# A change to a kernel

A Trainium2 kernel in Tile for eight cores. Each change is traced through the code before it is run; then its result is given, and at the end why.

## The inputs

From the reference program:

~~~python
kernel_name = 'mk_decoder_postln_d1_seqx_r8_51a411'
~~~

The reference program's inputs, by name, type and shape, before any split over the cores:

~~~text
x: bfloat16 [4, 256, 256]
ctx_512: bfloat16 [4, 256, 64]
L0_attn_Wq: bfloat16 [256, 256]
L0_attn_Wk: bfloat16 [256, 64]
L0_attn_Wv: bfloat16 [256, 64]
L0_attn_Wo: bfloat16 [256, 256]
L0_xattn_W0: bfloat16 [8, 64, 32]
L0_xattn_a_self0: bfloat16 [8, 32]
L0_xattn_a_neigh0: bfloat16 [8, 32]
L0_xattn_b0: bfloat16 [8, 32]
L0_xattn_W1: bfloat16 [8, 256, 32]
L0_xattn_a_self1: bfloat16 [8, 32]
L0_xattn_a_neigh1: bfloat16 [8, 32]
L0_xattn_b1: bfloat16 [8, 32]
L0_ffn_gate_w: bfloat16 [256, 8]
L0_ffn_gate_b: bfloat16 [8]
L0_ffn_w1: bfloat16 [8, 256, 1024]
L0_ffn_b1: bfloat16 [8, 1024]
L0_ffn_w2: bfloat16 [8, 1024, 256]
L0_ffn_b2: bfloat16 [8, 256]
~~~

## The kernel

This version passes the check below.

~~~python
import numpy as np
import concourse.bass as bass
from concourse import mybir
from concourse.kernels.custom_comms.operand import DstId, remote_transfer
from concourse.libnrt import PhysicalAddress, get_dma_mask_from_physical, logical_to_physical_core_id
BF = mybir.dt.bfloat16
F32 = mybir.dt.float32
F32R = mybir.dt.float32r
U32 = mybir.dt.uint32
I32 = mybir.dt.int32
ACT = mybir.ActivationFunctionType
ALU = mybir.AluOpType
AX = mybir.AxisListType
ENG = mybir.EngineType
G8 = [list(range(8))]
ISQ = float(1.0 / np.sqrt(np.float32(8.0)))
def input_shard_spec():
    return {
        "x": (("core_a", "core_b"), None, None),
        "ctx_512": (("core_a", "core_b"), None, None),
    }
def _tables():
    theta = (1.0 / 10000.0 ** (2.0 * np.arange(4, dtype=np.float32) / 8)).astype(np.float32)
    ang = np.arange(256, dtype=np.float32)[:, None] * theta[None, :]
    cos, sin = np.cos(ang).astype(np.float32), np.sin(ang).astype(np.float32)
    pair = (np.arange(128) % 8) // 2
    sign = np.where(np.arange(128) % 2 == 0, -1.0, 1.0).astype(np.float32)
    ck, sk = cos.T[pair], sin.T[pair] * sign[:, None]
    rope = np.concatenate([ck, sk], 1)
    row = np.arange(128)
    maskj = (((row % 32) // 8)[:, None] == np.arange(4)[None, :]).astype(np.float32)
    iota = np.broadcast_to(np.arange(8, dtype=np.float32)[None], (128, 8))
    heads = ((row // 8)[:, None] == (row // 8)[None, :]).astype(np.float32)
    grp = ((row[:, None] // 4) == np.arange(8)[None, :]).astype(np.float32)
    rep = ((row[:, None] % 4) == np.arange(4)[None, :]).astype(np.float32)
    hmask = np.concatenate([((row // 32)[:, None] + 4 * kb == np.arange(8)[None, :]) for kb in range(2)], 1).astype(np.float32)
    misc = np.concatenate([maskj, iota, heads, grp, rep, hmask], 1)
    causal, bias = [], []
    for r in range(2):
        causal.append((row[:, None] <= (2 * np.arange(64) + r)[None, :]).astype(np.float32))
        bias.append(np.where(np.arange(256)[None, :] <= (2 * row + r)[:, None], 0.0, -1.0e30).astype(np.float32))
    sel = np.zeros((16, 8, 128), np.float32)
    for h in range(8):
        sel[8 + h, h] = 1.0
    c = np.ascontiguousarray
    return c(rope), c(misc), c(np.stack(causal)), c(np.stack(bias)), sel.reshape(16, 1024)
def _route(arm, rank, sender=None):
    def phys_of(r):
        return logical_to_physical_core_id(arm.logical - arm.logical % 8 + r, arm.node_id_4, trn_type="TRN2")
    phys = phys_of(rank)
    mask = get_dma_mask_from_physical(arm.pa.phys if sender is None else phys_of(sender), phys)
    pa = PhysicalAddress.from_phys(phys)
    return DstId(rid=pa.rid, pnc=pa.pnc), [e for e in range(16) if mask >> e & 1]
def _mask(engines):
    return sum(1 << e for e in engines)
def kernel(tc, ins, outs):
    nc = tc.nc
    out = outs[0]
    rope_np, misc_np, causal_np, bias_np, sel_np = _tables()
    rope_t = nc.inline_tensor(rope_np, name="tab_rope")
    misc_t = nc.inline_tensor(misc_np, name="tab_misc")
    causal_t = nc.inline_tensor(causal_np, name="tab_causal")
    bias_t = nc.inline_tensor(bias_np, name="tab_bias")
    sel_t = nc.inline_tensor(sel_np, name="tab_sel")
    with (
        tc.tile_pool(name="sb", bufs=1) as sb,
        tc.tile_pool(name="wk", bufs=3) as wk,
        tc.tile_pool(name="ps_sc", bufs=4, space=bass.MemoryType.PSUM) as ps_sc,
        tc.tile_pool(name="ps_mm", bufs=2, space=bass.MemoryType.PSUM) as ps_mm,
        tc.tile_pool(name="ps_pv", bufs=2, space=bass.MemoryType.PSUM) as ps_pv,
        tc.manual_schedule(),
    ):
        def sct(name):
            return ps_sc.tile([128, 512], F32, name=name, tag="sc")
        def mmt(name):
            return ps_mm.tile([128, 512], F32, name=name, tag="mm")
        def pvt(name):
            return ps_pv.tile([128, 512], F32, name=name, tag="pv")
        wz = sb.tile([128, 512], BF, name="wz")
        nc.vector.memset(wz[:], 0.0)
        identf = sb.tile([128, 128], F32, name="identf")
        nc.gpsimd.memset(identf[:], 0.0)
        nc.gpsimd.affine_select(out=identf[:], in_=identf[:], compare_op=ALU.not_equal, fill=1.0, base=0, pattern=[[-1, 128]], channel_multiplier=1)
        ident = sb.tile([128, 128], BF, name="ident")
        nc.gpsimd.tensor_copy(ident[:], identf[:])
        def busy(dst, n, w=512):
            for _ in range(n):
                nc.tensor.matmul(dst[:, 0:w], lhsT=wz[:, 0:128], rhs=wz[:, 0:w], start=True, stop=True)
        busy(pvt("warm"), 7)
        x_sb = sb.tile([128, 2, 256], BF, name="x_sb")
        nc.sync.dma_start(out=x_sb[:], in_=ins["x"][0].rearrange("(t p) d -> p t d", p=128))
        wkk = sb.tile([128, 2, 64], BF, name="wkk")
        nc.scalar.dma_start(out=wkk[:], in_=ins["L0_attn_Wk"].rearrange("(k p) n -> p k n", p=128))
        wq = sb.tile([128, 2, 256], BF, name="wq")
        nc.scalar.dma_start(out=wq[:], in_=ins["L0_attn_Wq"].rearrange("(k p) n -> p k n", p=128))
        rope = sb.tile([128, 2, 256], F32, name="rope")
        nc.sync.dma_start(out=rope[:], in_=rope_t[:, :].rearrange("p (s n) -> p s n", s=2))
        misc = sb.tile([128, misc_np.shape[1]], F32, name="misc")
        nc.scalar.dma_start(out=misc[:], in_=misc_t[:, :])
        maskj = misc[:, 0:4]
        iota8 = misc[:, 4:12]
        heads = misc[:, 12:140]
        grp8 = misc[0:32, 140:148]
        rep4 = misc[0:32, 148:152]
        hmask = misc[:, 152:168].rearrange("p (b h) -> p b h", b=2)
        wv = sb.tile([128, 2, 64], BF, name="wv")
        nc.scalar.dma_start(out=wv[:], in_=ins["L0_attn_Wv"].rearrange("(k p) n -> p k n", p=128))
        pe_par = nc.tensor.snap(nc.tensor.partition_id() % 2)
        dve_par = nc.vector.snap(nc.vector.partition_id() % 2)
        sp_par = nc.sync.snap(nc.sync.partition_id() % 2)
        pool_par = nc.gpsimd.snap(nc.gpsimd.partition_id() % 2)
        pool_opar = nc.gpsimd.snap(1 - pool_par)
        cmask = sb.tile([128, 64], F32, name="cmask")
        nc.sync.dma_start(out=cmask[:], in_=causal_t[bass.ds(sp_par, 1), :, :].rearrange("a p f -> (a p) f"))
        ctx = sb.tile([128, 2, 64], BF, name="ctx")
        nc.sync.dma_start(out=ctx[:], in_=ins["ctx_512"][0].rearrange("(i two) d -> i two d", two=2))
        w0 = sb.tile([64, 8, 32], BF, name="w0")
        nc.sync.dma_start(out=w0[:], in_=ins["L0_xattn_W0"].rearrange("h f o -> f h o"))
        def bload(key, rows, n, eng=nc.sync):
            t = sb.tile([rows, n], BF, name="bc_" + key)
            ap = ins[key][:]
            if len(ins[key].shape) == 2:
                ap = ap.rearrange("h o -> (h o)")
            eng.dma_start(out=t[:], in_=ap.rearrange("(a n) -> a n", a=1).broadcast_to([rows, n]))
            return t
        arow = sb.tile([8, 128], BF, name="arow")
        for i, key in enumerate(("a_self0", "a_neigh0", "a_self1", "a_neigh1")):
            nc.sync.dma_start(out=arow[2 * i:2 * i + 2, :], in_=ins["L0_xattn_" + key].rearrange("(b h) o -> b (h o)", b=2))
        b0r = bload("L0_xattn_b0", 1, 256, nc.gpsimd)
        selr = sb.tile([128, 8, 128], F32R, name="selr")
        nc.vector.memset(selr[:].bitcast(F32), 0.0)
        t0 = sb.tile([128, 384], F32R, name="t0")
        t1o = sb.tile([128, 128], F32R, name="t1o")
        t1n = sb.tile([128, 128], F32R, name="t1n")
        for t in (t0, t1o, t1n):
            nc.vector.memset(t[:].bitcast(F32), 0.0)
        nc.gpsimd.dma_start(out=selr[0:16].bitcast(F32), in_=sel_t[:, :].rearrange("k (h n) -> k h n", h=8))
        fw1 = sb.tile([128, 8, 2, 1024], BF, name="fw1")
        fw2 = sb.tile([128, 8, 8, 256], BF, name="fw2")
        def wload(e):
            nc.sync.dma_start(out=fw1[:, e], in_=ins["L0_ffn_w1"][e].rearrange("(k p) f -> p k f", p=128))
            nc.sync.dma_start(out=fw2[:, e], in_=ins["L0_ffn_w2"][e].rearrange("(b p) d -> p b d", p=128))
        wload(0)
        wo = sb.tile([64, 4, 256], BF, name="wo")
        wo_src = ins["L0_attn_Wo"].rearrange("(g j d) n -> j g d n", g=8, j=4)
        for j in range(4):
            nc.sync.dma_start(out=wo[:, j, :], in_=wo_src[j])
        xq = sb.tile([128, 256], BF, name="xq")
        nc.sync.dma_start(out=xq[:], in_=ins["x"][0].rearrange("(i two) d -> i two d", two=2)[:, bass.ds(sp_par, 1), :])
        w1g = sb.tile([128, 2, 8, 32], BF, name="w1g")
        for k in range(2):
            nc.sync.dma_start(out=w1g[:, k], in_=ins["L0_xattn_W1"][:, 128 * k:128 * k + 128, :].rearrange("h f o -> f h o"))
        cbias = sb.tile([128, 256], F32, name="cbias")
        nc.sync.dma_start(out=cbias[:], in_=bias_t[bass.ds(sp_par, 1), :, :].rearrange("a p f -> (a p) f"))
        b1r = bload("L0_xattn_b1", 1, 256)
        for e in range(1, 5):
            wload(e)
        gb = bload("L0_ffn_gate_b", 128, 8)
        gw = sb.tile([128, 2, 8], BF, name="gw")
        nc.sync.dma_start(out=gw[:], in_=ins["L0_ffn_gate_w"].rearrange("(k p) e -> p k e", p=128))
        fb1 = sb.tile([64, 128], BF, name="fb1")
        nc.sync.dma_start(out=fb1[:], in_=ins["L0_ffn_b1"].rearrange("e (b p) -> (e b) p", p=128))
        fb2 = sb.tile([8, 256], BF, name="fb2")
        nc.sync.dma_start(out=fb2[:], in_=ins["L0_ffn_b2"][:, :])
        nc.scalar.preload_act_table_set("natural_log_exp_and_others")
        vpad = sb.tile([128, 2, 8 * 144], F32R, name="vpad", tag="vpad")
        nc.gpsimd.memset(vpad[:].bitcast(F32), 0.0)
        vdiag = vpad[:].rearrange("p b (g c) -> p b g c", c=144)
        nc.gpsimd.memset(vdiag[:, :, :, 64:72].bitcast(F32), 1.0)
        eps_t = sb.tile([128, 1], F32, name="eps_t")
        nc.gpsimd.memset(eps_t[:], 1e-5)
        lnbig = sb.tile([128, 1], F32, name="lnbig")
        nc.gpsimd.memset(lnbig[:], float(np.log(1e10)))
        ones_r = sb.tile([1, 128], BF, name="ones_r")
        nc.gpsimd.memset(ones_r[:], 1.0)
        ones_c = sb.tile([128, 1], F32, name="ones_c")
        nc.gpsimd.memset(ones_c[:], 1.0)
        identr = sb.tile([128, 128], F32R, name="identr")
        nc.gpsimd.tensor_copy(identr[:], identf[:])
        wkr = sb.tile([128, 2, 2, 256], BF, name="wkr")
        wk_src = wkk[:].rearrange("p k (g d) -> p (k g) d", g=8)[:, :, None, :].broadcast_to([128, 16, 4, 8])
        wk_src2 = wkk[:].rearrange("p k (g n two) -> p (k g) n two", g=8, two=2)
        nc.vector.tensor_copy(wkr[:, 0].rearrange("p k (g r d) -> p (k g) r d", g=8, r=4), wk_src)
        wk_dst = wkr[:, 1].rearrange("p k (g r n two) -> p (k g) r n two", g=8, r=4, two=2)
        for i in range(2):
            nc.vector.tensor_copy(wk_dst[:, :, :, :, i], wk_src2[:, :, None, :, 1 - i].broadcast_to([128, 16, 4, 4]))
        wqs = sb.tile([128, 2, 256], BF, name="wqs")
        wq_p = wq[:].rearrange("p k (n two) -> p (k n) two", two=2)
        wqs_p = wqs[:].rearrange("p k (n two) -> p (k n) two", two=2)
        for i in range(2):
            nc.scalar.copy(wqs_p[:, :, i], wq_p[:, :, 1 - i])
        xT = sb.tile([128, 2, 256], BF, name="xT")
        for k in range(2):
            tp = ps_mm.tile([128, 256], BF, name="tp", tag="mm")
            for t in range(2):
                nc.tensor.transpose(tp[:, 128 * t:128 * t + 128], x_sb[:, t, 128 * k:128 * k + 128], ident[:])
            nc.vector.tensor_copy(xT[:, k, :], tp[:])
        xTo = xT[:].rearrange("p k (i two) -> p k two i", two=2)
        rope_own = rope[:].rearrange("p s (i two) -> p s two i", two=2)
        kT = sb.tile([128, 2, 256], F32R, name="kT")
        qr = sb.tile([128, 2, 128], F32, name="qr")
        qbd = sb.tile([128, 2, 4, 128], F32R, name="qbd", tag="qbd")
        kps, qps = [], []
        def proj(b):
            kp = mmt("kp") if b == 0 else pvt("kp")
            qp = mmt("qp") if b == 0 else pvt("qp")
            kps.append(kp)
            qps.append(qp)
            for i in range(2):
                for k in range(2):
                    nc.tensor.matmul(kp[:, 256 * i:256 * i + 256], lhsT=wkr[:, i, k, 128 * b:128 * b + 128], rhs=xT[:, k, :], start=(k == 0), stop=(k == 1))
            for i, w in ((0, wq), (1, wqs)):
                for k in range(2):
                    nc.tensor.matmul(qp[:, 128 * i:128 * i + 128], lhsT=w[:, k, 128 * b:128 * b + 128], rhs=xTo[:, k, bass.ds(pe_par, 1), :], start=(k == 0), stop=(k == 1))
        def rotate(b):
            kt = wk.tile([128, 2, 256], F32, name="kt", bufs=2)
            nc.vector.tensor_tensor(kt[:].rearrange("p s n -> p (s n)"), kps[b][:], rope[:].rearrange("p s n -> p (s n)"), op=ALU.mult)
            nc.gpsimd.tensor_tensor(kT[:, b, :], kt[:, 0, :], kt[:, 1, :], op=ALU.add)
            qt = wk.tile([128, 2, 128], F32, name="qt", bufs=2)
            nc.vector.tensor_tensor(qt[:].rearrange("p s (a n) -> p s a n", a=1), qps[b][:, 0:256].rearrange("p (s a n) -> p s a n", s=2, a=1), rope_own[:, :, bass.ds(dve_par, 1), :], op=ALU.mult)
            nc.vector.tensor_tensor(qr[:, b], qt[:, 0, :], qt[:, 1, :], op=ALU.add)
            for j in range(4):
                if j < 2 or (b == 1 and j < 3):
                    nc.vector.tensor_scalar(qbd[:, b, j, :], qr[:, b], maskj[:, j:j + 1], None, op0=ALU.mult)
                elif b == 0:
                    nc.scalar.activation(qbd[:, b, j, :], qr[:, b], ACT.Copy, scale=maskj[:, j:j + 1])
                else:
                    nc.gpsimd.tensor_scalar(qbd[:, b, j, :], qr[:, b], maskj[:, j:j + 1], None, op0=ALU.mult)
        proj(0)
        proj(1)
        vp = qps[1]
        for t in range(2):
            for k in range(2):
                nc.tensor.matmul(vp[:, 256 + 64 * t:320 + 64 * t], lhsT=xT[:, k, 128 * t:128 * t + 128], rhs=wv[:, k, :], start=(k == 0), stop=(k == 1))
        rotate(0)
        cm4 = cmask[:, None, :].broadcast_to([128, 4, 64])
        def qk(b, t, gi):
            sc = sct("sc")
            rows = slice(32 * gi, 32 * gi + 32)
            if t == 0:
                nc.tensor.matmul(sc[:], lhsT=kT[rows, b, 0:128], rhs=qbd[rows, b].rearrange("p j q -> p (j q)"), start=True, stop=True, tile_position=(32 * gi, 0))
            else:
                nc.tensor.matmul(sc[:, 0:256].rearrange("p (j q) -> p j q", j=4), lhsT=kT[rows, b, 128:256], rhs=qbd[rows, b, :, 64:128], start=True, stop=True, tile_position=(32 * gi, 0))
            return sc
        def expo(t, sc):
            w = 128 if t == 0 else 64
            pt = wk.tile([128, 4, w], F32R, name=f"pt{t}", tag=f"pt{t}", bufs=6)
            nc.scalar.activation(pt[:], sc[:, 0:4 * w].rearrange("p (j q) -> p j q", j=4), ACT.Exp, scale=ISQ)
            return pt
        def mask(pt, eng=nc.vector):
            eng.tensor_tensor(pt[:, :, 0:64], pt[:, :, 0:64].bitcast(F32), cm4, op=ALU.mult)
        def pv_acc(b, t, gi, pt):
            g = 4 * b + gi
            lhs = vpad[:, t, 136 * g:136 * g + 128]
            lo = pvs[0][:, 0:256].rearrange("p (j q) -> p j q", j=4)
            hi = pvs[1][:, 0:256].rearrange("p (j q) -> p j q", j=4)
            if t == 0:
                nc.tensor.matmul(lo, lhsT=lhs, rhs=pt[:, :, 0:64], start=(g == 0), stop=(g == 7))
                nc.tensor.matmul(hi, lhsT=lhs, rhs=pt[:, :, 64:128], start=(g == 0), stop=False)
            else:
                nc.tensor.matmul(hi, lhsT=lhs, rhs=pt[:], start=False, stop=(g == 7))
        oT = sb.tile([64, 4, 128], F32R, name="oT")
        def normalise(half):
            src = pvs[half]
            rs = wk.tile([64, 256], F32, name="rs", tag="pt1", bufs=6)
            nc.vector.reciprocal(rs[:], src[64:128, 0:256])
            nc.vector.tensor_tensor(oT[:, :, 64 * half:64 * half + 64], src[0:64, 0:256].rearrange("p (j q) -> p j q", j=4), rs[:].rearrange("p (j q) -> p j q", j=4), op=ALU.mult)
        tiles = [(b, t, gi) for b, t in ((0, 0), (1, 0), (0, 1), (1, 1)) for gi in range(4)]
        busy(mmt("busy"), 4)
        scs = [qk(*tiles[i]) for i in range(4)]
        pts = [expo(0, sc) for sc in scs]
        prep = ps_mm.tile([128, 392], BF, name="prep", tag="mm")
        for r in range(2):
            nc.tensor.transpose(prep[0:64, 136 + 128 * r:264 + 128 * r], ctx[:, r, :], ident[:])
        for b in range(2):
            nc.tensor.transpose(prep[:, 64 * b:64 * b + 64], w0[:].rearrange("p h o -> p (h o)")[:, 128 * b:128 * b + 128], ident[0:64, 0:64])
        nc.tensor.transpose(prep[:, 128:136], arow[:], ident[0:8, 0:8])
        busy(mmt("busy"), 5)
        rotate(1)
        for t in range(2):
            nc.vector.tensor_copy(vdiag[:, t, :, 0:8], vp[:, 256 + 64 * t:320 + 64 * t].rearrange("p (g d) -> p g d", g=8))
        pvs = [pvt("pva"), pvt("pvb")]
        wor = sb.tile([64, 4, 256], F32R, name="wor")
        for i in range(4):
            mask(pts[i])
        w0T = sb.tile([128, 128], BF, name="w0T")
        av = sb.tile([128, 2, 2, 2, 8], BF, name="av")
        wsn0 = sb.tile([64, 16], F32R, name="wsn0")
        cT = sb.tile([64, 2, 128], BF, name="cT")
        cTr = sb.tile([64, 2, 128], F32R, name="cTr")
        kmx = sb.tile([128, 2], F32, name="kmx")
        qmx = sb.tile([128, 2], F32, name="qmx")
        okf = sb.tile([128, 2], F32, name="okf")
        oki = sb.tile([1, 1], I32, name="oki")
        def bound(stage):
            if stage == 0:
                nc.vector.tensor_reduce(qmx[:], qr[:], axis=AX.X, op=ALU.max, apply_absolute_value=True)
                nc.vector.tensor_reduce(kmx[:], kT[:].bitcast(F32), axis=AX.X, op=ALU.max, apply_absolute_value=True)
                nc.vector.tensor_tensor(qmx[:], qmx[:], kmx[:], op=ALU.mult)
            elif stage == 1:
                bdp = mmt("bdp")
                nc.tensor.matmul(bdp[:, 0:2], lhsT=heads, rhs=qmx[:], start=True, stop=True)
                nc.vector.tensor_scalar(okf[:], bdp[:, 0:2], float(np.float32(60.0 / ISQ)), None, op0=ALU.is_le)
            else:
                okp = mmt("okp")
                nc.tensor.matmul(okp[0:1, 0:2], lhsT=ones_c[:], rhs=okf[:], start=True, stop=True)
                nc.vector.tensor_reduce(oki[:], okp[0:1, 0:2], axis=AX.X, op=ALU.min)
        def spread_s(bank, b, s):
            nc.tensor.matmul(bank[:].rearrange("p (h n) -> p h n", h=2), lhsT=s, rhs=identr[:, 2 * b:2 * b + 2, None].broadcast_to([128, 2, 256]), start=True, stop=False, skip_group_check=True)
        def spread_t(bank, b, t, c0, w):
            for i in range(2):
                nc.tensor.matmul(bank[:, 256 * i + c0:256 * i + c0 + w], lhsT=selr[:, 2 * b + i, :], rhs=t, start=False, stop=False, skip_group_check=True)
        def bend(A, bank, b, c0, c1, eng):
            src = bank[:].rearrange("p (h n) -> p h n", h=2)[:, :, c0:c1]
            if eng is nc.scalar:
                nc.scalar.activation(A[:, 2 * b:2 * b + 2, c0:c1], src, ACT.Relu, scale=-0.8)
            else:
                nc.vector.tensor_scalar(A[:, 2 * b:2 * b + 2, c0:c1], src, 0.0, -0.8, op0=ALU.min, op1=ALU.mult)
        def addback(A, bank, b, c0, c1):
            dst = bank[:].rearrange("p (h n) -> p h n", h=2)[:, :, c0:c1]
            nc.tensor.matmul(dst, lhsT=identr[:], rhs=A[:, 2 * b:2 * b + 2, c0:c1], start=False, stop=False, skip_group_check=True)
        A0 = sb.tile([128, 8, 256], F32R, name="A0", tag="A")
        feat0 = sb.tile([128, 2, 8, 66], BF, name="feat0")
        nc.gpsimd.memset(feat0[:, :, :, 32:33], 1.0)
        nc.gpsimd.memset(feat0[:, :, :, 65:66], 0.0)
        fs0 = sb.tile([128, 2, 8, 32], F32, name="fs0")
        for i in range(4, 22, 2):
            pair = (i, i + 1)
            if i < 16:
                scs = [qk(*tiles[k]) for k in pair]
                pts += [expo(tiles[i][1], sc) for sc in scs]
            if i == 18:
                bound(2)
                okv = nc.values_load(oki[0:1, 0:1], engines=[ENG.PE, ENG.Activation, ENG.DVE], min_val=0, max_val=128)
            if i >= 6:
                for k in pair:
                    pv_acc(*tiles[k - 6], pts[k - 6])
            if i < 16:
                for k in pair:
                    mask(pts[k], nc.gpsimd if k % 3 == 0 else nc.vector)
            if i == 4:
                nc.vector.tensor_copy(cT[:].rearrange("p r n -> p (r n)"), prep[0:64, 136:392])
                nc.gpsimd.tensor_copy(cTr[:], cT[:])
                nc.vector.tensor_copy(w0T[:], prep[:, 0:128])
                for l in range(2):
                    nc.vector.tensor_tensor(av[:, l], prep[:, 128 + 4 * l:132 + 4 * l].rearrange("p (s b) -> p s b", s=2)[:, :, :, None].broadcast_to([128, 2, 2, 8]), hmask[:, None].broadcast_to([128, 2, 2, 8]), op=ALU.mult)
            if i == 6:
                bound(0)
            if i == 8:
                wsp = mmt("wsp")
                for b in range(2):
                    nc.tensor.matmul(wsp[0:64, 0:16].rearrange("p (s h) -> p s h", s=2), lhsT=w0T[:, 64 * b:64 * b + 64], rhs=av[:, 0, :, b, :], start=(b == 0), stop=(b == 1))
                nc.vector.tensor_copy(wsn0[:], wsp[0:64, 0:16])
            if i == 12:
                bound(1)
                stp = mmt("stp")
                nc.tensor.matmul(stp[0:16, 0:256], lhsT=wsn0[:], rhs=cTr[:].rearrange("p r n -> p (r n)"), start=True, stop=True)
                nc.tensor.matmul(stp[0:16, 256:384].rearrange("p (a n) -> p a n", a=1), lhsT=wsn0[:], rhs=cTr[:, bass.ds(pe_par, 1), :], start=True, stop=True)
            if i == 14:
                nc.vector.tensor_copy(t0[0:16], stp[0:16, 0:384])
                fp = mmt("fp")
                for r in range(2):
                    nc.tensor.matmul(fp[:, 256 * r:256 * r + 256], lhsT=cT[:, r, :], rhs=w0[:].rearrange("p h o -> p (h o)"), start=True, stop=False)
                    nc.tensor.matmul(fp[:, 256 * r:256 * r + 256], lhsT=ones_r[:], rhs=b0r[:], start=False, stop=True)
            if i == 16:
                banks0 = [sct("tb") for _ in range(4)]
            if i >= 18:
                for b in (0, 1) if i == 18 else (2, 3):
                    spread_s(banks0[b], b, t0[:, 256:384])
                    spread_t(banks0[b], b, t0[:, 0:256], 0, 256)
                    bend(A0, banks0[b], b, 0, 256, nc.scalar)
            if i == 18:
                nc.scalar.copy(fs0[:].rearrange("p r h o -> p (r h o)"), fp[:])
        for r in range(2):
            nc.gpsimd.tensor_copy(feat0[:, r, :, 0:32], fs0[:, r])
            nc.gpsimd.tensor_tensor(feat0[:, r, :, 33:65], fs0[:, r], feat0[:, r, :, 0:32], op=ALU.subtract)
        normalise(0)
        normalise(1)
        nc.gpsimd.tensor_copy(wor[:], wo[:])
        w1r = sb.tile([128, 2, 272], F32R, name="w1r")
        nc.gpsimd.tensor_copy(w1r[:, :, 0:256], w1g[:].rearrange("p k h o -> p k (h o)"))
        wide = tc.alloc_semaphore("wide")
        with tc.If(okv < 128):
            fs = [wk.tile([128, 2, 256], F32, name="fs", tag="pt0", bufs=6) for _ in range(2)]
            ft = fs[0][:].rearrange("p a n -> p (a n)").rearrange("p (j q) -> p j q", j=4)
            sel32 = [wk.tile([32, 4, 128], F32R, name="sel32", tag="pt0", bufs=6) for _ in range(2)]
            mx = sb.tile([128, 32], F32, name="mx")
            mbd = wk.tile([32, 4, 128], F32R, name="mbd", tag="pt0", bufs=6)
            fe = wk.tile([128, 4, 128], F32R, name="fe", tag="pt0", bufs=6)
            fl = wk.tile([64, 256], F32, name="fl", tag="pt1", bufs=6)
            fp0, fp1 = mmt("fp0"), mmt("fp1")
            finished = {}
            with tc.tile_critical(name="wide", done=finished):
                count = [0]
                def step(eng, ops):
                    if count[0]:
                        eng.wait_ge(wide, count[0])
                    for what, a, kw in ops:
                        last = getattr(eng, what)(*a, **kw)
                    last.then_inc(wide, 1)
                    count[0] += 1
                def op(what, *a, **kw):
                    return (what, a, kw)
                V, S, T = nc.vector, nc.scalar, nc.tensor
                step(V, [op("tensor_copy", sel32[c][:], grp8[:, 4 * c:4 * c + 4, None].broadcast_to([32, 4, 128])) for c in range(2)])
                for g in range(8):
                    rows = slice(32 * (g % 4), 32 * (g % 4) + 32)
                    step(T, [
                        op("matmul", (fp0, fp1)[j // 2][:, 256 * (j % 2):256 * (j % 2) + 256], lhsT=qbd[rows, g // 4, j, :], rhs=kT[rows, g // 4, :], start=(j % 2 == 0), stop=True, tile_position=(32 * (g % 4), 0), skip_group_check=True)
                        for j in range(4)
                    ])
                    for c, fp in enumerate((fp0, fp1)):
                        step(V, [op("tensor_tensor", fs[c][:], fp[:].rearrange("p (j n) -> p j n", j=2), cbias[:, None, :].broadcast_to([128, 2, 256]), op=ALU.add)])
                    step(V, [op("tensor_reduce", mx[:, 4 * g + 2 * c:4 * g + 2 * c + 2], fs[c][:], axis=AX.X, op=ALU.max) for c in range(2)])
                step(T, [op("transpose", fp0[0:32, 0:128], mx[:], identf[:])])
                step(V, [op("scalar_tensor_tensor", mbd[:], fp0[0:32, None, 0:128].broadcast_to([32, 4, 128]), -1.0, rep4[:, :, None].broadcast_to([32, 4, 128]), op0=ALU.mult, op1=ALU.mult)])
                for t in range(2):
                    q0, w = 64 * t, 128 - 64 * t
                    for g in range(8):
                        b, rows = g // 4, slice(32 * (g % 4), 32 * (g % 4) + 32)
                        sc = fp1[:, 0:4 * w].rearrange("p (j q) -> p j q", j=4)
                        step(T, [op("matmul", sc, lhsT=sel32[g // 4][:, g % 4, :], rhs=mbd[:, :, q0:128], start=True, stop=False)])
                        step(T, [op("matmul", sc, lhsT=kT[rows, b, 128 * t:128 * t + 128], rhs=qbd[rows, b, :, q0:128], start=False, stop=True, tile_position=(32 * (g % 4), 0))])
                        step(V, [op("tensor_scalar", ft[:, :, 0:w], sc, 0.0, None, op0=ALU.min)])
                        step(S, [op("activation", fe[:, :, 0:w], ft[:, :, 0:w], ACT.Exp, scale=ISQ)])
                        step(V, [op("tensor_tensor", fe[:, :, 0:64], fe[:, :, 0:64].bitcast(F32), cm4, op=ALU.mult)])
                        lhs = vpad[:, t, 136 * g:136 * g + 128]
                        hi = pvs[1][:, 0:256].rearrange("p (j q) -> p j q", j=4)
                        if t == 0:
                            step(T, [
                                op("matmul", pvs[0][:, 0:256].rearrange("p (j q) -> p j q", j=4), lhsT=lhs, rhs=fe[:, :, 0:64], start=(g == 0), stop=(g == 7)),
                                op("matmul", hi, lhsT=lhs, rhs=fe[:, :, 64:128], start=(g == 0), stop=False),
                            ])
                        else:
                            step(T, [op("matmul", hi, lhsT=lhs, rhs=fe[:, :, 0:64], start=False, stop=(g == 7))])
                for half in range(2):
                    step(S, [op("activation", fl[:], pvs[half][64:128, 0:256], ACT.Ln)])
                    step(S, [op("activation", fl[:], fl[:], ACT.Exp, scale=-1.0)])
                    step(V, [op("tensor_tensor", oT[:, :, 64 * half:64 * half + 64], pvs[half][0:64, 0:256].rearrange("p (j q) -> p j q", j=4), fl[:].rearrange("p (j q) -> p j q", j=4), op=ALU.mult)])
                finished[(wide, count[0])] = [*fs, *sel32, mx, mbd, fe, fl, fp0, fp1, pvs[0], pvs[1], oT]
        yp = mmt("yp")
        nc.tensor.matmul(yp[:, 0:256], lhsT=ident[:], rhs=xq[:], start=True, stop=False)
        for j in range(4):
            nc.tensor.matmul(yp[:, 0:256], lhsT=oT[:, j, :], rhs=wor[:, j, :], start=False, stop=(j == 3))
        w1Tp = ps_pv.tile([128, 2, 256], BF, name="w1Tp", tag="pv")
        for b in range(2):
            for k in range(2):
                nc.tensor.transpose(w1Tp[:, b, 128 * k:128 * k + 128], w1g[:, k].rearrange("p h o -> p (h o)")[:, 128 * b:128 * b + 128], ident[:])
        for b in range(4):
            addback(A0, banks0[b], b, 0, 256)
        w1T = sb.tile([128, 2, 256], BF, name="w1T")
        nc.scalar.copy(w1T[:], w1Tp[:])
        def ln_stats(src, nm, st=None):
            if st is None:
                st = sb.tile([128, 6], F32, name="st" + nm)
                nc.vector.bn_stats(st[:], src)
            mv = sb.tile([128, 2], F32, name="mv" + nm)
            nc.vector.bn_aggr(mv[:], st[:])
            lv = sb.tile([128, 1], F32, name="lv" + nm)
            nc.scalar.activation(lv[:], mv[:, 1:2], ACT.Ln, bias=eps_t[:])
            rstd = sb.tile([128, 1], F32, name="rstd" + nm)
            nc.scalar.activation(rstd[:], lv[:], ACT.Exp, scale=-0.5)
            return mv, rstd
        def layernorm(dst, src, nm, st=None):
            mv, rstd = ln_stats(src, nm, st)
            nc.vector.tensor_scalar(dst, src, mv[:, 0:1], rstd[:], op0=ALU.subtract, op1=ALU.mult)
        x1p = sb.tile([128, 256], F32, name="x1p")
        x1 = sb.tile([128, 256], F32, name="x1")
        st1 = sb.tile([128, 6], F32, name="st1")
        nc.vector.bn_stats(st1[:], yp[:, 0:256])
        mv1 = sb.tile([128, 2], F32, name="mv1")
        nc.vector.bn_aggr(mv1[:], st1[:])
        lv1, std1, big1, rstd1 = [sb.tile([128, 1], F32, name=n) for n in ("lv1", "std1", "big1", "rstd1")]
        nc.scalar.activation(lv1[:], mv1[:, 1:2], ACT.Ln, bias=eps_t[:])
        nc.scalar.activation(std1[:], lv1[:], ACT.Exp, scale=0.5)
        nc.scalar.activation(big1[:], lv1[:], ACT.Exp, scale=-0.5, bias=lnbig[:])
        mst = sb.tile([128, 1], F32, name="mst")
        nc.vector.tensor_tensor(mst[:], mv1[:, 0:1], std1[:], op=ALU.add)
        mk0 = sb.tile([128, 2, 128], F32, name="mk0")
        nc.vector.tensor_scalar(mk0[:], yp[:, 0:256].rearrange("p (i two) -> p two i", two=2), mst[:], big1[:], op0=ALU.subtract, op1=ALU.mult)
        nc.scalar.copy(x1p[:], yp[:, 0:256])
        nc.scalar.activation(rstd1[:], lv1[:], ACT.Exp, scale=-0.5)
        wsp1 = pvt("wsp1")
        for k in range(2):
            for b in range(2):
                nc.tensor.matmul(wsp1[:, 16 * k:16 * k + 16].rearrange("p (s h) -> p s h", s=2), lhsT=w1T[:, b, 128 * k:128 * k + 128], rhs=av[:, 1, :, b, :], start=(b == 0), stop=(b == 1))
        mk1 = sb.tile([128, 2, 128], F32, name="mk1")
        x1v = x1p[:].rearrange("p (i two) -> p two i", two=2)
        for i, par in enumerate((pool_par, pool_opar)):
            nc.gpsimd.tensor_scalar(mk1[:, i:i + 1, :], x1v[:, bass.ds(par, 1), :], mst[:], big1[:], op0=ALU.subtract, op1=ALU.mult)
        nc.gpsimd.tensor_scalar(x1[:], x1p[:], mv1[:, 0:1], rstd1[:], op0=ALU.subtract, op1=ALU.mult)
        def gat(l, banks, feats, mk, A, finish):
            mkf = mk[:].rearrange("p r i -> p (r i)")
            nm = sb.tile([128, 8], F32, name=f"nm{l}")
            P = sb.tile([128, 8, 256], BF, name=f"P{l}", tag="P")
            e = sb.tile([128, 9, 256], F32, name=f"e{l}", tag="vpad")
            pos = [mmt("po") for _ in range(2)]
            ptps, PTs = {}, {}
            spun = []
            def spin(n):
                for _ in range(n):
                    spun.append(n)
                    nc.tensor.matmul(pos[1][:, 256:512], lhsT=wz[:, 0:128], rhs=wz[:, 0:256], start=len(spun) == 1, stop=False, skip_group_check=True)
            def te(h):
                nc.vector.tensor_tensor_reduce(out=e[:, h, :], in0=banks[h // 2][:, 256 * (h % 2):256 * (h % 2) + 256], in1=mkf, scale=-1.0, scalar=3.0e38, op0=ALU.add, op1=ALU.min, accum_out=nm[:, h:h + 1])
                nc.scalar.activation(P[:, h, :], e[:, h, :], ACT.Exp, bias=nm[:, h:h + 1], scale=-1.0)
            def pt_pe(hp):
                ptps[hp] = ps_pv.tile([128, 2, 2, 128], BF, name="ptp", tag="pv")
                for hh in range(2):
                    for r in range(2):
                        nc.tensor.transpose(ptps[hp][:, hh, r, :], P[:, 2 * hp + hh, 128 * r:128 * r + 128], ident[:])
            def pt_evac(hp):
                PTs[hp] = wk.tile([128, 2, 2, 128], BF, name="PT", tag="PT")
                nc.vector.tensor_copy(PTs[hp][:], ptps[hp][:])
            def pv(hp):
                pov = pos[hp // 2][:, 0:132].rearrange("p (h c) -> p h c", h=4)
                for hh in range(2):
                    h4, h = 2 * (hp % 2) + hh, 2 * hp + hh
                    for r in range(2):
                        nc.tensor.matmul(pov[:, h4, :], lhsT=PTs[hp][:, hh, r, :], rhs=feats[r][:, h, 0:33], start=(h4 == 0 and r == 0), stop=False, skip_group_check=True)
                        nc.tensor.matmul(pov[:, h4, 0:32], lhsT=PTs[hp][:, hh, r, :], rhs=feats[r][:, h, 33:65], start=False, stop=(r == 1), skip_group_check=True)
            rcs, zs, exs, ms = {}, {}, {}, {}
            def norm_a(half):
                pov = pos[half][:, 0:132].rearrange("p (h c) -> p h c", h=4)
                rcs[half] = sb.tile([128, 4, 1], F32, name=f"rc{l}{half}")
                nc.vector.reciprocal(rcs[half][:], pov[:, :, 32:33])
            def norm_b(half):
                pov = pos[half][:, 0:132].rearrange("p (h c) -> p h c", h=4)
                zs[half] = sb.tile([128, 128], F32, name=f"z{l}{half}")
                nc.vector.tensor_tensor(zs[half][:].rearrange("p (h o) -> p h o", h=4), pov[:, :, 0:32], rcs[half][:].broadcast_to([128, 4, 32]), op=ALU.mult)
                exs[half] = sb.tile([128, 128], F32, name=f"ex{l}{half}")
                nc.scalar.activation(exs[half][:], zs[half][:], ACT.Exp)
            def norm_c(half):
                ms[half] = sb.tile([128, 128], F32, name=f"m{l}{half}")
                if l == 0:
                    (nc.vector if half else nc.gpsimd).tensor_scalar(ms[half][:], zs[half][:], 0.0, None, op0=ALU.max)
                else:
                    nc.vector.scalar_tensor_tensor(ms[half][:], zs[half][:], 0.0, x1[:, 128 * half:128 * half + 128], op0=ALU.max, op1=ALU.add)
            def elu(half, dst):
                nc.vector.scalar_tensor_tensor(dst, exs[half][:], 1.0, ms[half][:], op0=ALU.min, op1=ALU.add)
            if l == 0:
                for h in range(4):
                    te(h)
                    if h == 0:
                        nc.scalar.copy(w1r[:, :, 256:272], wsp1[:, 0:32].rearrange("p (k n) -> p k n", k=2))
            else:
                for b in range(4):
                    spread_t(banks[b], b, t1n[:], 128, 128)
                    bend(A, banks[b], b, 128, 256, nc.scalar if b else nc.vector)
                for b in range(4):
                    addback(A, banks[b], b, 128, 256)
                for h in range(4):
                    te(h)
            te(4)
            pt_pe(0)
            spin(2)
            te(5)
            pt_evac(0)
            te(6)
            pt_pe(1)
            pv(0)
            spin(1)
            te(7)
            pt_evac(1)
            pt_pe(2)
            pv(1)
            pt_evac(2)
            norm_a(0)
            norm_b(0)
            pt_pe(3)
            pv(2)
            spin(3)
            pt_evac(3)
            norm_c(0)
            pv(3)
            return finish(elu, norm_a, norm_b, norm_c)
        hT = sb.tile([128, 2, 128], F32R, name="hT")
        def fin0(elu, norm_a, norm_b, norm_c):
            hs, hTps = [], []
            for half in range(2):
                hs.append(sb.tile([128, 128], F32, name=f"h{half}"))
                hTps.append(pvt("hTp"))
            def turn(half):
                elu(half, hs[half][:])
                nc.tensor.transpose(hTps[half][:, 0:128], hs[half][:], identf[:])
            def proj1(k):
                nc.tensor.matmul(t1p[0:16, 0:128], lhsT=w1r[:, k, 256:272], rhs=hT[:, k, :], start=(k == 0), stop=(k == 1))
                nc.tensor.matmul(f1p[:, 0:256], lhsT=hT[:, k, :], rhs=w1r[:, k, 0:256], start=False, stop=(k == 1), skip_group_check=True)
            idle = sct("idle")
            busy(idle, 5, 256)
            turn(0)
            t1p = mmt("t1p")
            norm_a(1)
            norm_b(1)
            f1p = mmt("f1p")
            nc.tensor.matmul(f1p[:, 0:256], lhsT=ones_r[:], rhs=b1r[:], start=True, stop=False, skip_group_check=True)
            busy(idle, 4, 256)
            norm_c(1)
            nc.vector.tensor_scalar(hT[:, 0, :], hTps[0][:, 0:128], -1.0, None, op0=ALU.add)
            turn(1)
            proj1(0)
            busy(idle, 2, 256)
            nc.vector.tensor_scalar(hT[:, 1, :], hTps[1][:, 0:128], -1.0, None, op0=ALU.add)
            proj1(1)
            nc.vector.tensor_copy(t1o[0:16], t1p[0:16, 0:128])
            return f1p
        f1p = gat(0, banks0, [feat0[:, 0], feat0[:, 1]], mk0, A0, fin0)
        banks1 = [sct("tb") for _ in range(4)]
        A1 = sb.tile([128, 8, 256], F32R, name="A1", tag="A")
        fs1 = sb.tile([128, 8, 32], F32, name="fs1")
        nc.scalar.copy(fs1[:], f1p[:, 0:256].rearrange("p (h o) -> p h o", h=8))
        for b in range(4):
            spread_s(banks1[b], b, t1o[:])
            spread_t(banks1[b], b, t1o[:], 0, 128)
            bend(A1, banks1[b], b, 0, 128, nc.vector if b % 2 else nc.scalar)
        for b in range(4):
            addback(A1, banks1[b], b, 0, 128)
        f1o = sb.tile([128, 8, 66], BF, name="f1o")
        f1n = sb.tile([128, 8, 66], BF, name="f1n")
        nc.gpsimd.memset(f1o[:, :, 32:33], 1.0)
        nc.gpsimd.memset(f1o[:, :, 65:66], 0.0)
        def split():
            nc.gpsimd.tensor_copy(f1o[:, :, 0:32], fs1[:])
            nc.gpsimd.tensor_tensor(f1o[:, :, 33:65], fs1[:], f1o[:, :, 0:32], op=ALU.subtract)
        def swap(mine, theirs, width, meanwhile=None):
            with tc.collective(replica_groups=G8, shared_outs=[theirs], sems=2) as cc:
                passed = cc.remote_sem_update_broadcast(cc.sems[1]).ins
                for arm in tc.SwitchCoreId([ENG.Pool], n=512):
                    dst, eng = _route(arm, (arm.logical % 8) ^ 1)
                    cc.remote_dma_fused([remote_transfer(dst_ids=[dst], dma_engine_mask=_mask(eng[:width]), remote_sem=cc.sems[0].sem, src=mine, dst=theirs)])
                if meanwhile:
                    meanwhile()
                cc.wait_inc(cc.sems[0], width, acquire=[theirs])
                cc.wait_inc(cc.sems[1], passed.remote_sem_inc(), block_collective=True)
        swap(t1o[0:16], t1n[0:16], 8, split)
        swap(f1o[:], f1n[:], 16)
        nc.gpsimd.tensor_copy(fw1[0:1, 5, 0, 0:1], f1n[0:1, 0, 0:1])
        for e in range(5, 8):
            wload(e)
        x2p = sb.tile([128, 256], F32, name="x2p")
        st2 = sb.tile([128, 2, 6], F32, name="st2")
        def fin1(elu, norm_a, norm_b, norm_c):
            for half in range(2):
                if half:
                    norm_a(1)
                    norm_b(1)
                    norm_c(1)
                part = x2p[:, 128 * half:128 * half + 128]
                elu(half, part)
                nc.vector.bn_stats(st2[:, half, :], part)
        gat(1, banks1, [f1o[:], f1n[:]], mk1, A1, fin1)
        x2 = sb.tile([128, 256], F32, name="x2")
        layernorm(x2[:], x2p[:], "2", st2)
        warm2 = sct("warm2")
        busy(warm2, 10)
        nc.scalar.preload_act_table_set("gelu_apprx_tanh_and_others")
        gwf = sb.tile([128, 2, 8], F32, name="gwf")
        nc.gpsimd.tensor_copy(gwf[:], gw[:])
        b2r = sb.tile([8, 256], F32R, name="b2r")
        nc.gpsimd.tensor_copy(b2r[:], fb2[:])
        b1p = ps_mm.tile([128, 64], BF, name="b1p", tag="mm")
        nc.tensor.transpose(b1p[:], fb1[:], ident[0:64, 0:64])
        b1T = sb.tile([128, 64], F32, name="b1T")
        busy(warm2, 4)
        x2Tp = mmt("x2Tp")
        for k in range(2):
            nc.tensor.transpose(x2Tp[:, 128 * k:128 * k + 128], x2[:, 128 * k:128 * k + 128], identf[:])
        busy(warm2, 2)
        x2Tb = sb.tile([128, 2, 128], BF, name="x2Tb")
        nc.vector.tensor_copy(x2Tb[:].rearrange("p k n -> p (k n)"), x2Tp[:, 0:256])
        nc.vector.tensor_copy(b1T[:], b1p[:])
        x2T = sb.tile([128, 2, 128], F32, name="x2T")
        nc.vector.tensor_copy(x2T[:].rearrange("p k n -> p (k n)"), x2Tp[:, 0:256])
        hids = []
        def gemm1(e):
            hid = wk.tile([128, 8, 128], BF, name="hid", tag="pt0", bufs=6)
            for q in range(2):
                hp = sct("hp")
                for f in range(4):
                    fb = 4 * q + f
                    for k in range(2):
                        nc.tensor.matmul(hp[:, 128 * f:128 * f + 128], lhsT=fw1[:, e, k, 128 * fb:128 * fb + 128], rhs=x2Tb[:, k, :], start=(k == 0), stop=(k == 1))
                for f in range(4):
                    fb = 4 * q + f
                    nc.scalar.activation(hid[:, fb, :], hp[:, 128 * f:128 * f + 128], ACT.Gelu_apprx_tanh, bias=b1T[:, 8 * e + fb:8 * e + fb + 1])
            hids.append(hid)
        gemm1(0)
        lgp = mmt("lgp")
        for k in range(2):
            nc.tensor.matmul(lgp[:, 0:8], lhsT=x2T[:, k, :], rhs=gwf[:, k, :], start=(k == 0), stop=(k == 1))
        lg = sb.tile([128, 8], F32, name="lg")
        nc.vector.tensor_tensor(lg[:], lgp[:, 0:8], gb[:], op=ALU.add)
        mx8 = sb.tile([128, 8], F32, name="mx8")
        nc.vector.max(mx8[:], lg[:])
        ix8 = sb.tile([128, 8], U32, name="ix8")
        nc.vector.max_index(ix8[:], mx8[:], lg[:])
        ixf = sb.tile([128, 2], F32, name="ixf")
        nc.vector.tensor_copy(ixf[:], ix8[:, 0:2])
        dl = sb.tile([128, 1], F32, name="dl")
        nc.vector.tensor_tensor(dl[:], mx8[:, 0:1], mx8[:, 1:2], op=ALU.subtract)
        th = sb.tile([128, 1], F32, name="th")
        nc.scalar.activation(th[:], dl[:], ACT.Tanh, scale=0.5)
        wt = sb.tile([128, 2], F32, name="wt")
        nc.vector.tensor_scalar(wt[:, 0:1], th[:], 0.5, 0.5, op0=ALU.mult, op1=ALU.add)
        nc.vector.tensor_scalar(wt[:, 1:2], th[:], -0.5, 0.5, op0=ALU.mult, op1=ALU.add)
        oh = sb.tile([128, 2, 8], F32, name="oh")
        for k in range(2):
            nc.vector.tensor_scalar(oh[:, k, :], iota8, ixf[:, k:k + 1], wt[:, k:k + 1], op0=ALU.is_equal, op1=ALU.mult)
        comb = sb.tile([128, 8], F32, name="comb")
        nc.vector.tensor_tensor(comb[:], oh[:, 0, :], oh[:, 1, :], op=ALU.add)
        gemm1(1)
        acc = sb.tile([128, 256], F32, name="acc")
        cbT = sb.tile([8, 128], F32R, name="cbT")
        for e in range(8):
            ye = pvt("ye")
            for fb in range(8):
                nc.tensor.matmul(ye[:, 0:256], lhsT=hids[e][:, fb, :], rhs=fw2[:, e, fb, :], start=(fb == 0), stop=(fb == 7))
            nc.vector.scalar_tensor_tensor(acc[:], ye[:, 0:256], comb[:, e:e + 1], x2[:] if e == 0 else acc[:], op0=ALU.mult, op1=ALU.add)
            if e == 3:
                cbp = mmt("cbp")
                nc.tensor.transpose(cbp[0:8, 0:128], comb[:], identf[:])
                nc.vector.tensor_copy(cbT[:], cbp[0:8, 0:128])
            if e == 4:
                yb = mmt("yb")
                nc.tensor.matmul(yb[:, 0:256], lhsT=cbT[:], rhs=b2r[:], start=True, stop=True)
                nc.vector.tensor_tensor(acc[:], yb[:, 0:256], acc[:], op=ALU.add)
            if e < 6:
                gemm1(e + 2)
            if e == 5:
                nc.scalar.preload_act_table_set("natural_log_exp_and_others")
        ob = sb.tile([128, 256], BF, name="ob")
        layernorm(ob[:], acc[:], "3")
        oall = sb.tile([128, 8, 256], BF, name="oall", tag="qbd")
        nc.gpsimd.memset(oall[:], 0.0)
        with tc.collective(replica_groups=G8, shared_outs=[oall[:]], sems=1) as cc:
            for arm in tc.SwitchCoreId([ENG.Pool], n=512):
                rank = arm.logical % 8
                dst, eng = _route(arm, 0)
                cc.remote_dma_fused([remote_transfer(dst_ids=[dst], dma_engine_mask=_mask(eng), remote_sem=cc.sems[0].sem, src=ob[:], dst=oall[:, rank, :])])
                if rank == 0:
                    cc.wait_inc(cc.sems[0], sum(len(_route(arm, 0, r)[1]) for r in range(8)), acquire=[oall[:]])
        nc.sync.dma_start(
            out=out.rearrange("b (i two) d -> i b (two d)", two=2),
            in_=oall[:].rearrange("p (b two) d -> p b (two d)", two=2),
        )
~~~

## The check

Each version is built for the chip and then run in the instruction-level simulator with its race detector on. The run must end, and the outputs must be finite and agree with the reference within bounds. A version can fail by a data race, a semaphore race, a deadlock, NaN or inf, wrong values, a read of memory that it has not written, or a refusal by the build. The simulator fills memory that was never written with NaN and refuses most reads of bytes that still belong to an earlier tile. Tile gives a tile its slot at its first write; tiles of one tag take their slots in the order in which the code first writes them, while other ready work may be reordered; a deadlock over slots is found when the kernel is built.

## Change 1, to the kernel above

~~~diff
--- before.py
+++ after.py
@@ -262,8 +262,11 @@
         oT = sb.tile([64, 4, 128], F32R, name="oT")
         def normalise(half):
             src = pvs[half]
+            lns = wk.tile([64, 256], F32, name="lns", tag="pt1", bufs=6)
+            nc.scalar.activation(lns[:], src[64:128, 0:256], ACT.Ln)
             rs = wk.tile([64, 256], F32, name="rs", tag="pt1", bufs=6)
-            nc.vector.reciprocal(rs[:], src[64:128, 0:256])
+            nc.scalar.activation(rs[:], lns[:], ACT.Exp, scale=-1.0)
+            yield
             nc.vector.tensor_tensor(oT[:, :, 64 * half:64 * half + 64], src[0:64, 0:256].rearrange("p (j q) -> p j q", j=4), rs[:].rearrange("p (j q) -> p j q", j=4), op=ALU.mult)
         tiles = [(b, t, gi) for b, t in ((0, 0), (1, 0), (0, 1), (1, 1)) for gi in range(4)]
         busy(mmt("busy"), 4)
@@ -281,6 +284,7 @@
             nc.vector.tensor_copy(vdiag[:, t, :, 0:8], vp[:, 256 + 64 * t:320 + 64 * t].rearrange("p (g d) -> p g d", g=8))
         pvs = [pvt("pva"), pvt("pvb")]
         wor = sb.tile([64, 4, 256], F32R, name="wor")
+        nc.gpsimd.tensor_copy(wor[:], wo[:])
         for i in range(4):
             mask(pts[i])
         w0T = sb.tile([128, 128], BF, name="w0T")
@@ -331,7 +335,6 @@
                 pts += [expo(tiles[i][1], sc) for sc in scs]
             if i == 18:
                 bound(2)
-                okv = nc.values_load(oki[0:1, 0:1], engines=[ENG.PE, ENG.Activation, ENG.DVE], min_val=0, max_val=128)
             if i >= 6:
                 for k in pair:
                     pv_acc(*tiles[k - 6], pts[k - 6])
@@ -364,19 +367,22 @@
                     nc.tensor.matmul(fp[:, 256 * r:256 * r + 256], lhsT=ones_r[:], rhs=b0r[:], start=False, stop=True)
             if i == 16:
                 banks0 = [sct("tb") for _ in range(4)]
+                norm0 = normalise(0)
+                next(norm0)
             if i >= 18:
                 for b in (0, 1) if i == 18 else (2, 3):
                     spread_s(banks0[b], b, t0[:, 256:384])
                     spread_t(banks0[b], b, t0[:, 0:256], 0, 256)
-                    bend(A0, banks0[b], b, 0, 256, nc.scalar)
             if i == 18:
-                nc.scalar.copy(fs0[:].rearrange("p r h o -> p (r h o)"), fp[:])
-        for r in range(2):
-            nc.gpsimd.tensor_copy(feat0[:, r, :, 0:32], fs0[:, r])
-            nc.gpsimd.tensor_tensor(feat0[:, r, :, 33:65], fs0[:, r], feat0[:, r, :, 0:32], op=ALU.subtract)
-        normalise(0)
-        normalise(1)
-        nc.gpsimd.tensor_copy(wor[:], wo[:])
+                bend(A0, banks0[0], 0, 0, 256, nc.scalar)
+                bend(A0, banks0[1], 1, 0, 256, nc.vector)
+                next(norm0, None)
+        norm1 = normalise(1)
+        next(norm1)
+        bend(A0, banks0[3], 3, 0, 256, nc.vector)
+        bend(A0, banks0[2], 2, 0, 256, nc.scalar)
+        okv = nc.values_load(oki[0:1, 0:1], engines=[ENG.PE, ENG.Activation, ENG.DVE], min_val=0, max_val=128)
+        next(norm1, None)
         w1r = sb.tile([128, 2, 272], F32R, name="w1r")
         nc.gpsimd.tensor_copy(w1r[:, :, 0:256], w1g[:].rearrange("p k h o -> p k (h o)"))
         wide = tc.alloc_semaphore("wide")
@@ -450,6 +456,10 @@
             addback(A0, banks0[b], b, 0, 256)
         w1T = sb.tile([128, 2, 256], BF, name="w1T")
         nc.scalar.copy(w1T[:], w1Tp[:])
+        nc.scalar.copy(fs0[:].rearrange("p r h o -> p (r h o)"), fp[:])
+        for r in range(2):
+            nc.gpsimd.tensor_copy(feat0[:, r, :, 0:32], fs0[:, r])
+            nc.gpsimd.tensor_tensor(feat0[:, r, :, 33:65], fs0[:, r], feat0[:, r, :, 0:32], op=ALU.subtract)
         def ln_stats(src, nm, st=None):
             if st is None:
                 st = sb.tile([128, 6], F32, name="st" + nm)
~~~

### Trace

1. Hunks in order.
   - `normalise` becomes a generator. It allocates `lns` and `rs` (tag `pt1`, 6 slots), runs Ln then Exp on ScalarE, yields, and then does the multiply into `oT`.
   - `wor` is copied earlier on GpSimd.
   - `values_load` leaves the `i == 18` block.
   - `norm0` starts at `i == 16`. The four `bend` calls are re-placed and split between ScalarE and VectorE. The `fs0` copy and the `feat0` splits leave this place. `normalise(1)`, two bends and `values_load` come after the loop.
   - The `fs0` copy from `fp[:]` and the `feat0` splits are placed after the `w1T` copy, past the `tc.If(okv < 128)` block. This touches tag `mm` (2 PSUM slots).

2. Is `pvs[0]` complete when `norm0` reads it at `i == 16`? `pv_acc(*tiles[k - 6], ...)` runs tiles 0 and 1 at i=6, tiles 6 and 7 at i=12, tiles 10 and 11 at i=16, and tiles 14 and 15 at i=20. `lo` is written only under `if t == 0`, so by tiles 0 to 7, and g=7 closes with `stop=(g == 7)` at i=12. The denominators in `src[64:128, 0:256]` therefore exist four iterations earlier. Matmuls still running at i=16 go to `pvs[1]`, another tile and so another bank. `norm1` starts after the loop, after tile 15. Both reads follow the last writes, and Tile derives the waits.

3. Does `pt1` have slots? Tiles 8 to 15 make eight `pt1` tiles, all created by i=14. The ninth is `lns`, the tenth `rs`. With six slots they follow the third and fourth probability tiles (tiles 10 and 11), whose last read is `pv_acc` at i=16, issued just before `next(norm0)`. For `norm1` the predecessors are tiles 12 and 13, read at i=18. No wait points at later code, so no cycle arises here.

4. Are the new operands legal? Ln reads PSUM partitions 64 to 127 and writes SBUF partitions 0 to 63 in F32. ScalarE may read PSUM, and the start partitions are quadrant aligned. Exp with scale -1 gives the reciprocal. The Trainium skill's ScalarE page says `natural_log_exp_and_others` holds both functions, and that set is preloaded. The sum of exponentials is positive for a causal row, so Ln is finite. The final multiply reads one PSUM operand and one SBUF operand, within VectorE's limit of one tensor input from PSUM.

5. Do the generators finish? `next(norm0, None)` at i=18 and `next(norm1, None)` after the loop both run the multiply and swallow the end. `oT[:, :, 0:64]` and `oT[:, :, 64:128]` are both written before the If and before the `yp` matmuls. The If can overwrite them, as intended.

6. Are the bends complete? At i=18 banks 0 and 1 are spread, then bent on ScalarE and VectorE. At i=20 banks 2 and 3 are spread, and after the loop banks 3 and 2 are bent. All eight head planes of `A0` are written before `addback`. The VectorE form `min(x,0)*-0.8` equals the ScalarE form `Relu(-0.8*x)`. This closes.

7. `wor[:]` is written from `wo[:]`, whose four loads stand earlier. `oki` is written in `bound(2)` at i=18 and read by `values_load` after the loop and before `tc.If`. Both moves keep write before read.

8. Which tile does the moved `nc.scalar.copy(fs0[:]..., fp[:])` read? At i=14, `fp = mmt("fp")` binds the feature product: `cT`/`w0` matmuls plus the bias. In the If body stands `fp0, fp1 = mmt("fp0"), mmt("fp1")`, and then `for c, fp in enumerate((fp0, fp1)):`. That loop lies directly in `kernel`, inside `with` blocks and not inside a `def`; `with` opens no scope. The loop variable is the same local `fp`. Python executes the body while tracing whatever `okv` turns out to be on the chip. After g=0, c=1, `fp` is `fp1`; after g=7, c=1 it is still `fp1`. Nothing rebinds it before the moved copy. So the copy is emitted as a read of `fp1`. The original tile `fp` now has no reader at all.

9. Who writes `fp1`? Only the steps inside the If: `op("matmul", (fp0, fp1)[j // 2]...)` and later `sc = fp1[:, 0:4 * w]`. The If runs only when `okv < 128`. `okv` is the minimum over the two columns of `okp`, each a sum over 128 partitions of a 0/1 flag, so 128 when every head's bound is at most 60/ISQ, about 170. That bound sums eight products of max |q| and max |k|; ordinary inputs should stay below it, and the body is built as a fallback. The input values are not printed, so this branch is likely but not certain.

10. Branch skipped: no instruction has written `fp1` when ScalarE reads `fp1[:]`, all 128 partitions by 512 columns. The first write of `fp1` was jumped over. The bytes of its bank still belong to an earlier `mm` tile.

11. Could that earlier tile be `fp`, so that the values are right by luck? The order on `mm` is `stp` (i=12), `fp` (i=14), `okp` (i=18), `fp0`, `fp1`, `yp`. `stp` and `fp` hold the two slots, and `okp` follows `stp`. `fp0` is first written before `fp1`, and in turn it follows `fp`, so `fp1` follows `okp`: two columns of one row were last written there, with older `stp` data around them. Even if the slots fell the other way, the read is through a tile that was not written, and the check refuses this read of bytes of an earlier tile.

12. Branch taken: `fp1` last holds scores from `sc = fp1[...]`, 256 columns for t=1, with leftovers beside them. `fs0` would then be scores instead of features, and `feat0` would be wrong in every head. That outcome is finite wrong values.

13. Does slot order deadlock first? Because `fp` is never read after its matmuls, its release precedes the If, so `fp0` and `fp1` get slots. `yp` needs one slot and takes `fp0`'s. The copy needs `fp1`, already in its own slot. The two `po` tiles of `gat` wait for `yp` readers and the `fs0` copy, both earlier in code. No cycle is visible.

14. Ranking: the rebound name in step 8 is certain. Its face depends on `okv`. With ordinary inputs the If is skipped and the ScalarE copy is expected to stop on a read of a tile never written; with the fallback taken, wrong values follow. The remaining moves close. The forecast is a refused read of bytes that belong to another tile.

Verdict before the run: it reads memory that it has not written, or goes out of bounds (chance of passing: 4 in 100).

### Result

The version read memory that it had not written, or went out of bounds.

~~~text
concourse.bass_interp.WorkerFailure: Worker process crashed during simulation: 1 (exit code 1), 2 (exit code 1), 3 (exit code 1), 4 (exit code 1), 5 (exit code 1), 6 (exit code 1), 7 (exit code 1), 8 (exit code 1)
Worker 1 raised RuntimeError: Attempt to read data for psum tensor fp1_504 (id: 39) accessed memory that's potentially conflicting with
- fp_436 (line 76, id: 32)
- okp_451 (line 76, id: 37)
~~~

## Trying a fix

Steps 8 to 10 found this: the refused tensor `fp1_504` (id 39) is the rebound `fp`; `fp_436` and `okp_451` are earlier `mm` tiles. The copy must precede the If. Renaming the loop variable alone would hold `fp_436`'s slot while `fp0` and `fp1` need both.

~~~diff
--- before.py
+++ after.py
@@ -382,4 +382,5 @@
         bend(A0, banks0[3], 3, 0, 256, nc.vector)
         bend(A0, banks0[2], 2, 0, 256, nc.scalar)
+        nc.scalar.copy(fs0[:].rearrange("p r h o -> p (r h o)"), fp[:])
         okv = nc.values_load(oki[0:1, 0:1], engines=[ENG.PE, ENG.Activation, ENG.DVE], min_val=0, max_val=128)
         next(norm1, None)
@@ -457,5 +458,4 @@
         w1T = sb.tile([128, 2, 256], BF, name="w1T")
         nc.scalar.copy(w1T[:], w1Tp[:])
-        nc.scalar.copy(fs0[:].rearrange("p r h o -> p (r h o)"), fp[:])
         for r in range(2):
             nc.gpsimd.tensor_copy(feat0[:, r, :, 0:32], fs0[:, r])
~~~

Before the If, `fp` still names the feature product, so `fs0` gets written data and both `mm` slots are free for `fp0` and `fp1`. The `feat0` splits stay after the block and read only SBUF. The early read could expose a fault in the generator's `pt1` tiles or in the split bends, but their writes precede their reads and slot releases stand earlier. No deadlock is expected. Chance of passing: 90 in 100.

The patched version passed the check.

The pass confirms that the moved copy now reads the feature product and that no build deadlock over the `mm` slots arises; the patched version was not run on a chip. The patch cures the fault. It gives up the deferral of the `fs0` copy past the If; the `feat0` splits stay deferred. Directly after the `i == 18` bends should also serve, since `fp` is not yet rebound there; with the other hunks of change 1 that place was not run. No other hunk was tested alone, and the pass does not show the fallback branch run.

## Why change 1 failed

Two rules decide the case: a `with` block and a `for` loop open no Python scope, a rule of the language, and most reads of bytes that still belong to an earlier tile are refused, from the statement of the check. In the original kernel the copy stood under `if i == 18`, before the rebinding.

A chip (not run) would be harmed: the instruction addresses `fp1`'s place on either path, so `feat0` gets features only if that place happened to hold the intact `fp` bytes. By the message, `okp` followed `fp` there, and its matmul wrote `okp[0:1, 0:2]`, so even with the branch skipped two elements of row 0 would not be features.

The trace in hindsight. The forecast was right. Step 8 decided it, and step 10 gave the refused read.

Step 11 is false in "`okp` follows `stp`" and in "older `stp` data around them": the message lists both earlier tiles as conflicting with the one read, and each of these tiles is one bank, so `okp` had followed `fp` in the slot that `fp1` then took. `fp0`, which is live together with `fp1` inside the If, therefore had the other slot and did not follow `fp`, as the step says it did.

Step 2 is false in "four iterations earlier": the loop steps by 2, so from i=12 to i=16 is two iterations. Its conclusion stands.

The result settles the doubt of steps 9 and 12 in favour of the unwritten tile, and no build deadlock came first, as step 13 expected.

To carry over. When a statement is moved past a block traced in the same Python function, check whether any loop or assignment in that block rebinds a name the statement uses, even if the block is a run-time branch that is skipped.
